# A change to a kernel

A Trainium2 kernel in raw Bass. Each change is traced through the code before it is run; then its result is given, and at the end why.

## The inputs

From the reference program:

~~~python
kernel_name = 'mk_recurrent_d1_jaxref_r4_e15d0d'
_drawn_inputs = setup_inputs
def setup_inputs(seed: int=0):
    np.random.seed(seed)
    _w = jnp.asarray
    def _L0_attn_setup():
        import jax, jax.numpy as jnp
        import numpy as np
        import math
        N_EMBD = 256
        N_HEAD = 16
        HEAD_DIM = N_EMBD // N_HEAD
        BLOCK_SIZE = 512
        ROPE_BASE = 10000.0
        B, T = (4, 512)
        def _rope_cache(n_pos):
            theta = 1.0 / ROPE_BASE ** (jnp.arange(0, HEAD_DIM, 2, dtype=jnp.float32) / HEAD_DIM)
            idx_theta = jnp.arange(n_pos, dtype=jnp.float32)[:, None] * theta[None, :]
            return (jnp.cos(idx_theta), jnp.sin(idx_theta))
        def _apply_rope(x):
            cos, sin = _rope_cache(x.shape[1])
            cos = cos[None, :, None, :]
            sin = sin[None, :, None, :]
            xs = x.reshape(*x.shape[:-1], HEAD_DIM // 2, 2)
            x0, x1 = (xs[..., 0], xs[..., 1])
            out = jnp.stack([x0 * cos - x1 * sin, x1 * cos + x0 * sin], axis=-1)
            return out.reshape(x.shape)
        key = jax.random.key(seed)
        ks = jax.random.split(key, 5)
        x = jax.random.normal(ks[0], (B, T, N_EMBD), dtype=jnp.float32)
        s1 = 1.0 / math.sqrt(N_EMBD)
        W_attn = jax.random.uniform(ks[1], (N_EMBD, 3 * N_EMBD), jnp.float32, -s1, s1)
        b_attn = jax.random.uniform(ks[2], (3 * N_EMBD,), jnp.float32, -s1, s1)
        W_proj = jax.random.uniform(ks[3], (N_EMBD, N_EMBD), jnp.float32, -s1, s1)
        b_proj = jax.random.uniform(ks[4], (N_EMBD,), jnp.float32, -s1, s1)
        return {'x': x, 'W_attn': W_attn, 'b_attn': b_attn, 'W_proj': W_proj, 'b_proj': b_proj}
    _L0_attn_in = _L0_attn_setup()
    def _L0_ffn_setup():
        import jax, jax.numpy as jnp
        import numpy as np
        DIM = 256
        HIDDEN = 768
        SCALE = 1.0 / 127.0
        def _dequant(w_int, dtype):
            return w_int.astype(dtype) * jnp.asarray(SCALE, dtype)
        key = jax.random.key(seed)
        k_x, k_g, k_u, k_d = jax.random.split(key, 4)
        x = jax.random.normal(k_x, (4, 512, DIM), dtype=jnp.float32)
        w_gate = jax.random.randint(k_g, (HIDDEN, DIM), -127, 128, dtype=jnp.int32)
        w_up = jax.random.randint(k_u, (HIDDEN, DIM), -127, 128, dtype=jnp.int32)
        w_down = jax.random.randint(k_d, (DIM, HIDDEN), -127, 128, dtype=jnp.int32)
        return {'x': x, 'w_gate': w_gate, 'w_up': w_up, 'w_down': w_down}
    _L0_ffn_in = _L0_ffn_setup()
    _d = {'L0_attn_x': _L0_attn_in['x'], 'L0_attn_W_attn': _L0_attn_in['W_attn'], 'L0_attn_b_attn': _L0_attn_in['b_attn'], 'L0_attn_W_proj': _L0_attn_in['W_proj'], 'L0_attn_b_proj': _L0_attn_in['b_proj'], 'L0_ffn_w_gate': _L0_ffn_in['w_gate'], 'L0_ffn_w_up': _L0_ffn_in['w_up'], 'L0_ffn_w_down': _L0_ffn_in['w_down']}
    _x0 = _d['L0_attn_x']
    _d['L0_attn_x'] = jax.random.normal(jax.random.fold_in(jax.random.key(seed), 1), (8, 1024, 256), dtype=_x0.dtype)
    del _x0
    return _d
def setup_inputs(seed=0):
    import zlib
    import numpy as np
    out = dict(_drawn_inputs(seed))
    spreads = {}
    factors = {}
    for name, (base, spread) in spreads.items():
        noise = np.random.default_rng([zlib.crc32(name.encode()), seed]).standard_normal(out[name].shape)
        drawn = base * np.exp(spread * noise) if base else spread * noise
        out[name] = jnp.asarray(drawn.astype(out[name].dtype))
    for name, factor in factors.items():
        out[name] = (out[name] * factor).astype(out[name].dtype)
    return out
~~~

## The kernel

This version passes the check below. Parts that the changes do not touch are left out, as marked.

~~~python
import numpy as np
import concourse.bass as bass
from concourse import mybir
from contextlib import ExitStack
B, T, C, H, D, HID = 8, 1024, 256, 16, 16, 768
P = 128
TT = T // P
GROUPS, GH = 4, 4
STEPS = 9
MIXED = 2
CH = 512
PARTS = 3
MROW = PARTS * D
LOW_ROW = (2, 1)
TROW = MROW
MAXROW = TROW + TT
FAR = 65504.0
SIDE = 64
LEAD = 12
NST, NRING, NSET = 3, 4, 3
# ... lines 21 to 31 left out
def width(qc, kb):
    return (qc + 1) * CH - max(qc * CH, kb * P)
def placed(n):
    found, at = [], 0
    for qc, kb in BLOCKS[n]:
        found.append((qc, kb, at))
        at += width(qc, kb)
    assert at == CH
    return found
# ... lines 41 to 44 left out
def item_segments():
# ... lines 46 to 48 left out
    found = {}
    for n, kinds in enumerate(ITEMS):
        for half, kind in enumerate(kinds):
            c, p = rest[kind].pop(0)
            found[n, half] = {"A": [(4 * c + 2, c * CH, 3 * P, p), (4 * c, c * CH, P, p)],
                              "B": [(4 * c + 1, c * CH, 2 * P, k) for k in range(2)],
                              "E": [(4 * c + 3, c * CH, 4 * P, p)],
                              "F": [(c, 0, CH, p)]}[kind]
    assert not any(rest.values())
    return found
SEGMENTS = item_segments()
TASKS = {
    0: [("DN", 1, 2), ("YS", 3, 0), ("YS", 3, 1)],
    1: [("XC", 0), ("UPG", 0, 0)],
    2: [("V", 0, 1), ("LNS", 0)],
    3: [("XC", 1), ("YG", 1), ("DN", 1, 3)],
    4: [("YR", 1), ("LNS", 1), ("UPG", 0, 1), ("UPU", 0, 0)],
    5: [("LNS", 2), ("UPU", 0, 1), ("YB", 1), ("YC", 1), ("V", 1, 1), ("LNS", 3)],
    6: [("LNR",), ("V", 1, 0)],
    7: [("UPG", 0, 2), ("YN", 1, 0), ("MT", 1), ("YS", 0, 0), ("YN", 1, 1)],
    8: [("UPU", 0, 2)],
    9: [("LNA", 1), ("UPG", 0, 3)],
    10: [("UPU", 0, 3), ("LNA", 2)],
    11: [("LNA", 5), ("UPG", 0, 4)],
    12: [("FP", 0)],
    13: [("UPU", 0, 4)],
    14: [("YS", 0, 1), ("UPG", 0, 5), ("UPU", 0, 5)],
    15: [("LNA", 6), ("LNA", 3), ("FP", 1), ("LNA", 7), ("FP", 2), ("LNA", 4), ("LNA", 0)],
    16: [("UPG", 1, 0), ("MT", 2)],
    17: [("YS", 1, 0), ("TX", 0, 1), ("TX", 0, 0), ("TX", 1, 1), ("UPG", 1, 1)],
# ... lines 79 to 82 left out
    22: [("YR", 0), ("UPU", 1, 0), ("UPU", 1, 1)],
    23: [("UPG", 1, 2)],
    24: [("YB", 0), ("QK", 1, 1, 0), ("YC", 0), ("UPU", 1, 2)],
    25: [("FP", 3), ("MT", 3)],
    26: [("UPG", 1, 3), ("UPU", 1, 3)],
    27: [("YS", 2, 0), ("YN", 0, 0), ("UPG", 1, 4)],
    28: [("YS", 2, 1), ("UPU", 1, 4)],
    29: [("UPG", 1, 5)],
    30: [("YN", 0, 1), ("UPU", 1, 5)],
# ... lines 92 to 97 left out
SLOTS = GROUPS * STEPS
PRO_LN = [("LNS", p) for p in range(4)] + [("LNR",)] + [("LNA", tt) for tt in range(TT)]
FRONT = sorted([e for e, found in SEGMENTS.items() if all(t < 4 for t, _, _, _ in found)],
               key=lambda e: any(p for _, _, _, p in SEGMENTS[e]))
# ... lines 102 to 107 left out
def beside(items, tasks, each):
    found = []
    while items or tasks:
        found += tasks[:1] + items[:each]
        items, tasks = items[each:], tasks[1:]
    return found
# ... lines 114 to 123 left out
END_FROM = 16
END_TASKS = {
    9: [("YT", 0, 0)],
    15: [("YT", 1, 0), ("YT", 0, 1)],
    16: [("MT", 2), ("UPG", 1, 0)],
    17: [("FP", 3)],
    18: [("DN", 0, 0)],
    19: [("UPG", 1, 1), ("DN", 0, 1), ("YT", 1, 1), ("DN", 0, 2)],
    20: [("DN", 0, 3)],
    21: [("UPU", 1, 0)],
    22: [("UPU", 1, 1)],
    24: [("UPU", 1, 2)],
    25: [("UPG", 1, 2), ("UPG", 1, 3), ("UPU", 1, 3), ("MT", 3), ("UPG", 1, 4), ("UPU", 1, 4)],
    26: [("YT", 2, 0), ("UPG", 1, 5), ("UPU", 1, 5)],
# ... lines 138 to 144 left out
    return task[0] in ("LNS", "LNR", "LNA", "TX", "QK") or task[0] == "YS" and task[1] < 3 \
        or task[0] in PAIR and task[1] == 0 or task in (("V", 0, 0), ("MT", 0))
# ... lines 147 to 149 left out
def tasks_at(kind, slot):
    found = [] if kind == "last" and slot >= END_FROM else TASKS.get(slot, [])
    found = found + END_TASKS.get(slot, []) * (kind == "last")
    return [t for t in found if not (kind == "first" and of_last(t)) and not (kind == "last" and of_next(t))]
def has_max(kind, slot):
    return kind != "last" or slot + LEAD < SLOTS
LAG = {
    "scalar": {"TX": 0, "QD": 0, "QK": 0, "UPG": 0, "UPU": 0, "V": 0, "DN": 0, "FT": 0, "FP": 0, "MT": 0},
    "vector": {"TX": 0, "QK": 0, "UPG": 0, "DN": 0, "FT": 0, "YT": 0, "LNS": 0, "BP": 0, "YR": 1},
    "gpsimd": {"LNR": 2, "LNA": 0, "XC": 1, "UPU": 2, "HI": 4, "LO": 4, "FP": 2, "FP_G": 2, "FP_X": 4, "YN": 1, "YH": 1, "YL": 2},
    "sync": {"QK": 2, "MT": 0, "FP": 5, "YS": 0, "YG": 0, "YB": 0, "YC": 1},
}
PART_OF = {"HI": "UPU", "LO": "UPU", "FP_G": "FP", "FP_X": "FP", "YH": "YN", "YL": "YN"}
def parts_at(engine, kind, slot, half):
    found = []
    for name, late in sorted(LAG[engine].items(), key=lambda item: -item[1]):
        at = 2 * slot + half - late
        if at >= 0 and at % 2 == 0:
            found += [(name,) + t[1:] for t in tasks_at(kind, at // 2) if t[0] == PART_OF.get(name, name)]
    return found
def parts_of(engine, tasks):
    return [(name,) + t[1:] for t in tasks for name in LAG[engine] if t[0] == PART_OF.get(name, name)]
for _lags in LAG.values():
    for _slot, _tasks in list(TASKS.items()) + list(END_TASKS.items()):
        for _t in _tasks:
            for _name, _late in _lags.items():
                assert _t[0] != PART_OF.get(_name, _name) or 2 * _slot + _late < 2 * SLOTS, _t
# ... lines 177 to 180 left out
def names_of(kind, t):
    if t[0] == "MX":
        return (0, 1)
    return () if t[0] in ("LNS", "LNR", "LNA", "XC", "YS") + PAIR else ("",)
ORDER = {"pro": PRO, "epi": EPI}
for _kind in ("first", "mid", "last"):
    ORDER[_kind] = [t for slot in range(SLOTS)
                    for t in maxima_at(_kind, slot, 0) + tasks_at(_kind, slot) + maxima_at(_kind, slot, 1)]
class Tally:
    def __init__(self, events):
        self.seen = {k: [e for t in ORDER[k] for e in events(k, t)] for k in ORDER}
        n = {k: len(v) for k, v in self.seen.items()}
        self.base = {"pro": 0, "first": n["pro"], "mid": n["pro"] + n["first"]}
        self.each = n["mid"]
        self.base["last"] = self.base["mid"] + (B - 2) * self.each
        self.base["epi"] = self.base["last"] + n["last"]
    def at(self, kind, i, event):
        k = self.base[kind] + self.seen[kind].index(event) + 1
        return k + (i - 1) * self.each if kind == "mid" else k
def bank_uses():
    of = {}
    for kind in ORDER:
        n = 0
        for t in ORDER[kind]:
            for name in names_of(kind, t):
                of[kind, t, name] = n % NRING
                n += 1
    return of
BANK = bank_uses()
HID_SCALE = 0.25 * OUT_UNIT * QSCALE ** 3
NEWTON = 3
SCALE_STEPS = 14
RSTD_STEPS = 2 + 4 * NEWTON
LN_EACH = 2 * TT + RSTD_STEPS
USES = [Tally(lambda k, t, b=b: [(t, name) for name in names_of(k, t) if BANK[k, t, name] == b])
        for b in range(NRING)]
BY = {name: Tally(lambda k, t, name=name: [t] if t[0] in name.split("+") else [])
      for name in ("TX", "QD", "QK", "UPG+DN", "UPG", "UPU", "LNA", "YT", "FT", "FP", "MT")}
def body_before(kind, i):
    return {"pro": None, "first": ("pro", 0), "mid": ("first", 0) if i == 1 else ("mid", i - 1), "last": ("mid", B - 2),
            "epi": ("last", B - 1)}[kind]
def last_max(kind, i, t):
    u = 0 if kind == "pro" else t[1] or GROUPS
    return kind, i, [e for e in ORDER[kind] if e[0] == "MX" and max_of(kind, 0, e[1])[0] == u][-1]
def tanh_before(kind, i, task):
    k = BY["UPG+DN"].seen[kind].index(task) - 2
    if k >= 0:
        return kind, i, BY["UPG+DN"].seen[kind][k]
    before = body_before(kind, i)
    return None if before == ("pro", 0) else before + (BY["UPG+DN"].seen[before[0]][k],)
def th_buffer(kind, task):
    return BY["UPG+DN"].seen[kind].index(task) % 2
def pair_unit(i, g):
    return 4 * (i - (g == GROUPS - 1)) + g
def pairs_before(i, kt):
    return 2 * (i - kt) + kt
def pair_units(i, kt):
    return 4 * (i - kt) + 2 * kt + 2
def pair_number(i, kt, qc):
    return 4 * (i - kt) + 2 * kt + qc + 1
def turned(kind, task):
    return kind == "epi" or task[-1] == "end"
def own_batch(i, task):
    return i if task[-1] == "end" else i - 1
def mt_before(kind, i, task):
    g = task[1]
    if g != 1:
        return kind, i, ("MT", (g - 1) % GROUPS)
    return body_before(kind, i) + (("MT", 0),)
def ln_number(kind, i):
# ... lines 251 to 260 left out
def build_program(nc, x, w_attn, b_attn, w_proj, b_proj, w_gate_t, w_up_t, w_down_t, rope_cos, rope_sin, out):
# ... lines 262 to 265 left out
    parts_dram = nc.dram_tensor("parts_scratch", (2, 2, P, PARTS, T), fp16).ap()
    x_tiles = x.rearrange("b (t p) c -> b p t c", p=P)
    out_tiles = out.rearrange("b (t p) c -> b p t c", p=P)
    with ExitStack() as ctx:
        def sb(name, shape, dt):
            return ctx.enter_context(nc.sbuf_tensor(name, shape, dt))
        def sem(name):
            return ctx.enter_context(nc.semaphore(name))
        w16 = sb("w16", [P, 2, 2, 3 * C], fp16)
        w_pr = sb("w_pr", [P, 2, C], fp32)
        w_ga = sb("w_ga", [P, 2, HID], bf16)
        w_up = sb("w_up", [P, 2, HID], bf16)
        w_dn = sb("w_dn", [P, HID // P, C], bf16)
        b_four = sb("b_four", [4, P], fp32)
        cos_four = sb("cos_four", [4, SIDE], fp32)
        sin_four = sb("sin_four", [4, SIDE], fp32)
        b_tmp = sb("b_tmp", [4, 4, SIDE], fp32)
# ... lines 283 to 296 left out
        tri = sb("tri", [P, CH], fp32)
        parts = sb("parts", [P, 2, 2, T], fp16)
        xn = sb("xn", [P, TT, C], fp32)
        xh = sb("xh", [P, 2, T], fp16)
        xl = sb("xl", [P, 2, T], fp16)
        xh1 = sb("xh1", [P, 2, CH], fp16)
        xl1 = sb("xl1", [P, 2, CH], fp16)
# ... lines 304 to 306 left out
        pexp = sb("pexp", [P, NSET * GH, CH], fp32)
        yT = sb("yT", [P, 2, CH], fp32)
        yn = sb("yn", [P, TT, C], fp32)
        yp, rb = (yn[:, 4 * k:4 * k + 4, :].rearrange("p (q t) c -> p q (t c)", q=2) for k in range(2))
        ynT = sb("ynT", [P, 2, 2, 2, CH], fp16)
# ... lines 312 to 319 left out
        hT = sb("hT", [P, 2, HID // P, CH], fp16)
        th = sb("th", [P, 2, CH], fp32)
        ga = sb("ga", [P, 2, CH], fp32)
        ups = sb("ups", [P, 2, CH], fp32)
        hf = sb("hf", [P, 2, CH], fp32)
# ... lines 325 to 345 left out
        high_of = [th[:, u, 0:CH // 2].bitcast(fp16) for u in range(2)]
        bv_wide = ga[:, 0, 0:2 * P].rearrange("p (k n) -> p k n", k=2)
        st = ctx.enter_context(nc.psum_tensor("st", [P, NST, CH], fp32))
        ring = ctx.enter_context(nc.psum_tensor("ring", [P, NRING, CH], fp32))
        acc = ctx.enter_context(nc.psum_tensor("acc", [P, CH], fp32))
        x_in = sem("x_in")
        x_first = [sem(f"x_first{h}") for h in range(2)]
        w_in = {n: sem("w_in_" + n) for n in ("attn", "rope", "bias", "proj", "gate", "up", "down", "bias_v", "rest",
                                              "bias_two", "rope_four")}
        w_ready = sem("w_ready")
        w_high = sem("w_high")
        w_low = sem("w_low")
        w_chain = sem("w_chain")
        b_chain = sem("b_chain")
        b_turned = sem("b_turned")
        b_spread = sem("b_spread")
        b_dir_chain = sem("b_dir_chain")
        pick_ready = sem("pick_ready")
        low_chain = sem("low_chain")
        wide_high = sem("wide_high")
        wide_low = sem("wide_low")
        warm_ready = sem("warm_ready")
        qd_high = sem("qd_high")
        kc_in = sem("kc_in")
        kr_in = sem("kr_in")
        sub_done = sem("sub_done")
        bv_ready = sem("bv_ready")
        pr_high = sem("pr_high")
        pr_low = sem("pr_low")
        yt_high = sem("yt_high")
        bp_chain = sem("bp_chain")
        const_ready = sem("const_ready")
        ones_ready = sem("ones_ready")
        ln_chain = sem("ln_chain")
        xn_ready = sem("xn_ready")
        xh_ready = sem("xh_ready")
        xc_done = sem("xc_done")
        ring_ready = [sem(f"ring_ready{b}") for b in range(NRING)]
        ring_free = [sem(f"ring_free{b}") for b in range(NRING)]
        qk_high = sem("qk_high")
        k_const = sem("k_const")
        scale_chain = sem("scale_chain")
        wmax_turned = sem("wmax_turned")
        nb_ready = sem("nb_ready")
        parts_out = [sem("q_parts_out"), sem("k_parts_out")]
        stack_in = [sem(f"stack_in{g}") for g in range(GROUPS)]
        mp_chain = sem("mp_chain")
        mrow_in = [sem(f"mrow_in{g}") for g in range(GROUPS)]
        st_ready = sem("st_ready")
        exp_done = sem("exp_done")
        tri_done = sem("tri_done")
        tri_ready = sem("tri_ready")
        pv_done = sem("pv_done")
        acc_out = sem("acc_out")
        yrec_ready = sem("yrec_ready")
        y_moved = [sem(f"y_moved{q}") for q in range(2)]
        sums_in = sem("sums_in")
        inv_ready = sem("inv_ready")
        inv_out = sem("inv_out")
        rb_in = sem("rb_in")
        y_scaled = sem("y_scaled")
        y_high = sem("y_high")
        y_low = sem("y_low")
        const0 = sem("const0")
        th_ready = sem("th_ready")
        h_full = sem("h_full")
        h_high = sem("h_high")
        h_low = sem("h_low")
# ... lines 414 to 422 left out
        def turn(eng, we, wo, cos, sin, tmp, chain, base=0, scale=None):
            for dst, a, b in ((tmp[0], we, cos), (tmp[1], wo, sin), (tmp[2], wo, cos), (tmp[3], we, sin)):
                if scale is None:
                    last = eng.tensor_tensor(dst, a, b, ALU.mult)
                else:
                    last = eng.scalar_tensor_tensor(out=dst, in0=a, scalar=scale, in1=b, op0=ALU.mult, op1=ALU.mult)
            last.then_inc(chain, 1)
# ... lines 430 to 432 left out
        def wide(part, which, kt, cols):
            rows = w_wide[:, part, which, kt, :, :].rearrange("p q (a n) -> p (q a) n", a=2)[:, :, 0:MROW]
            return (rows.rearrange("p q (d r) -> p q d r", r=PARTS),
# ... lines 436 to 459 left out
        def bank(kind, task, name=""):
            return BANK[kind, task, name]
        def use(kind, i, task, name=""):
            return USES[bank(kind, task, name)].at(kind, i, (task, name))
        def wait_ready(eng, kind, i, task, name=""):
            eng.wait_ge(ring_ready[bank(kind, task, name)], use(kind, i, task, name))
        def wait_done(eng, kind, i, task, name=""):
            eng.wait_ge(ring_free[bank(kind, task, name)], use(kind, i, task, name))
        def load_stack(eng, pause, i, g, which, stores):
# ... lines 469 to 472 left out
            rows = parts_dram[g // 2, which, 64 * (g % 2):64 * (g % 2) + 64, :, :]
            sides = rows.rearrange("(p a d) r n -> a (d r) p n", a=2, d=D)
            for a in range(2):
                eng.dma_start(stack[SIDE * a:SIDE * a + MROW, g, :, :], sides[a]).then_inc(stack_in[g], 16)
        def rows_of_maxima(eng, g, sides):
            for a in sides:
                for part in range(2):
                    row = SIDE * a + MAXROW + part
                    first = 2 * TT * (2 * a + part)
                    eng.dma_start(q_st[row:row + 1, g, :, :].rearrange("o p (t n) -> o (p t) n", t=TT),
                                  mT[first:first + 2 * TT, :]).then_inc(mrow_in[g], 16)
        def run(engine, body, prologue, epilogue):
            prologue()
            body("first", 0)
            for i in range(1, B - 1):
                body("mid", i)
            body("last", B - 1)
# ... lines 490 to 497 left out
        def _(sp):
# ... lines 499 to 522 left out
            def lasting_rows(g0, g1, done):
                for stack, source, n in ((q_st, q_rows, TT), (k_st, k_rows, TT + 2)):
                    for a in range(2):
                        row = SIDE * a + TROW
# ... lines 527 to 534 left out
            def store_out(kind, i, t):
                tp = t[1]
                buf = tp % 2
                if kind == "epi":
# ... lines 539 to 544 left out
            def move_y(i, g, qc):
# ... lines 546 to 551 left out
                sp.dma_start(sums_dram[GH * (g % 2):GH * (g % 2) + GH, qc * CH:qc * CH + CH], yT[D:P:32, qc, :]).then_inc(y_moved[qc], 16)
# ... lines 553 to 571 left out
            def task(kind, i, t):
                if t[0] == "YS":
                    move_y(i, *t[1:])
                if t[0] == "YG":
                    gather_sums(i, *t[1:])
                if t[0] == "YB":
                    store_inverse(i, *t[1:])
                if t[0] == "YC":
                    spread_inverse(i, *t[1:])
                if t[0] == "QK":
                    _, hf_, which, c = t
                    if t == [u for u in BY["QK"].seen[kind] if u[1:3] == (hf_, which)][-1]:
                        store_parts(kind, i, hf_, which)
                        if hf_ == 0 and t == [u for u in BY["QK"].seen[kind] if u[1] == 0][-1]:
                            for g in range(2):
                                load_stacks(i + 1, g, 2 * i + 3)
                if t[0] == "MT":
                    store_maxima(kind, i, t[1])
                if t[0] == "FP":
                    store_out(kind, i, t)
                    if kind == "last" and t == ("FP", 3):
                        load_xo(i, 0)
                        load_xo(i, 1)
                    if t[1] < 2:
                        load_xo(own_batch(i, t), t[1] + 2)
            def prologue():
# ... lines 598 to 601 left out
                sp.dma_start(cos_four[:, :], rope_cos[0:1, :].rearrange("o (t n) -> (o t) n", n=SIDE))\
                    .then_inc(w_in["rope_four"], 16)
                sp.dma_start(sin_four[:, :], rope_sin[0:1, :].rearrange("o (t n) -> (o t) n", n=SIDE))\
# ... lines 605 to 629 left out
            def body(kind, i):
                for slot in range(SLOTS):
                    for half in range(2):
                        if half == 0 and slot == 0:
                            load_stacks(i, 2, 2 * i + 2)
                            if kind != "last":
# ... lines 636 to 638 left out
                            if kind != "first":
# ... lines 640 to 645 left out
            def epilogue():
                for t in parts_of("sync", EPI):
                    task("epi", B, t)
# ... lines 649 to 652 left out
        def _(pe):
            def take(kind, i, task, name=""):
                b = bank(kind, task, name)
                wait(pe, ring_free[b], use(kind, i, task, name) - 1)
                return ring[:, b, :], ring_ready[b]
            def scores(i, g, n, p):
# ... lines 659 to 662 left out
                for qc, kb, at in placed(n):
                    w = width(qc, kb)
                    q0 = (qc + 1) * CH - w
                    for a in range(2):
# ... lines 667 to 669 left out
                        rows = slice(SIDE * a, SIDE * a + MAXROW + 2)
                        mm = nc.tensor.matmul(st[:, (GH * n + 2 * p + a) % NST, at:at + w],
                                              k_st[rows, g, p, kb * P:(kb + 1) * P],
                                              q_st[rows, g, p, q0:q0 + w], start=True, stop=True)
                        if at + w == CH:
                            mm.then_inc(st_ready, 1)
            def maxima(kind, i, slot, half):
                _, g, s = max_of(kind, i, slot)
                t_ring = ("MX", slot, half)
                found = SEGMENTS[s, half]
                if (s, half) == (0, 0) and (kind, g) != ("pro", 0):
                    batch_of = 0 if kind == "pro" else i + (slot + LEAD) // SLOTS
# ... lines 682 to 686 left out
                for k, (t, k0, w, p) in enumerate(found):
                    for a in range(2):
                        if k == 0:
                            dst, ready = take(kind, i, t_ring, a)
                        else:
                            b = bank(kind, t_ring, a)
                            dst, ready = ring[:, b, :], ring_ready[b]
                        rows = slice(SIDE * a, SIDE * a + (MROW if whole else MAXROW))
                        mm = nc.tensor.matmul(dst[:, at:at + w], q_st[rows, g, p, t * P:(t + 1) * P],
                                              k_st[rows, g, p, k0:k0 + w], start=k == 0,
                                              stop=k == len(found) - 1)
                        if k == len(found) - 1:
                            mm.then_inc(ready, 1)
                    at += w
            def values(i, g, n):
# ... lines 702 to 708 left out
                found = value_blocks(n)
                for k, (m, block_) in enumerate(found):
                    qc, kb, at = placed(m)[block_]
                    w = width(qc, kb)
                    for j in range(GH):
                        mm = nc.tensor.matmul(acc[32 * j:32 * j + D + 1, CH - w:CH], v_pad[:, kb, GH * g + j, :],
                                              pexp[:, GH * (m % NSET) + j, at:at + w],
                                              start=k == 0 and n in (0, MIXED + 1),
                                              stop=k == len(found) - 1 and n in (MIXED, STEPS - 1))
                mm.then_inc(pv_done, 1)
            def products(dst, pairs):
                for k, (left, right) in enumerate(pairs):
                    mm = nc.tensor.matmul(dst, left, right, start=k == 0, stop=k == len(pairs) - 1)
                return mm
            def task(kind, i, t):
                if t[0] == "TX":
                    _, kt, c = t
                    pe.wait_ge(xn_ready, BY["LNA"].at(kind, i, [u for u in BY["LNA"].seen[kind] if u[1] // 4 == c][-1]))
                    dst, ready = take(kind, i, t)
                    for tt in range(4):
                        mm = nc.tensor.transpose(dst[:, tt * P:(tt + 1) * P],
                                                 xn[:, 4 * c + tt, kt * P:(kt + 1) * P], ident[:, :])
                    mm.then_inc(ready, 1)
                if t[0] == "QK":
                    _, hf_, which, c = t
# ... lines 734 to 736 left out
                    dst, ready = take(kind, i, t)
                    cols = slice(which * C + hf_ * P, which * C + hf_ * P + P)
                    toks = slice(c * CH, (c + 1) * CH)
                    products(dst, [pair for kt in range(2)
                                   for pair in ((w16[:, 0, kt, cols], xh[:, kt, toks]), (w16[:, 0, kt, cols], xl[:, kt, toks]),
                                                (w16[:, 1, kt, cols], xh[:, kt, toks]))]).then_inc(ready, 1)
                if t[0] == "QD":
                    _, which, p, c = t
                    for kt in range(2):
                        wait_done(pe, kind, i, ("TX", kt, c))
                    dst, ready = take(kind, i, t)
                    toks = slice(c * CH, (c + 1) * CH)
                    high, low_ = ([w_wide[:, part, which, kt, p, :] for kt in range(2)] for part in range(2))
                    products(dst, [pair for kt in range(2)
                                   for pair in ((high[kt], xh[:, kt, toks]), (high[kt], xl[:, kt, toks]),
                                                (low_[kt], xh[:, kt, toks]))]).then_inc(ready, 1)
                if t[0] == "V":
                    _, hf_, tq = t
                    dst, ready = take(kind, i, t)
                    cols = slice(2 * C + hf_ * P, 2 * C + hf_ * P + P)
                    for tt in range(4):
                        toks = slice((4 * tq + tt) * P, (4 * tq + tt + 1) * P)
                        mm = products(dst[:, tt * P:(tt + 1) * P],
                                      [pair for kt in range(2)
                                       for pair in ((xh[:, kt, toks], w16[:, 0, kt, cols]),
                                                    (xh[:, kt, toks], w16[:, 1, kt, cols]),
                                                    (xl[:, kt, toks], w16[:, 0, kt, cols]))])
                    mm.then_inc(ready, 1)
                if t[0] in ("UPG", "UPU"):
                    _, c, m = t
                    w = w_ga if t[0] == "UPG" else w_up
                    if t == ("UPG", 1, 0):
                        pe.wait_ge(xc_done, 2 * (i + 1))
                    dst, ready = take(kind, i, t)
                    high, low = (xh1, xl1) if c else (xh, xl)
                    products(dst, [(w[:, kt, m * P:(m + 1) * P], xpart[:, kt, 0:CH])
                                   for kt in range(2) for xpart in (high, low)]).then_inc(ready, 1)
                if t[0] == "DN":
                    c, tt = t[1:3]
                    if tt == 0:
                        pe.wait_ge(h_low, BY["UPU"].at(kind, i, ("UPU", c, HID // P - 1)))
                    dst, ready = take(kind, i, t)
                    products(dst[:, 0:C], [(hT[:, low, m, tt * P:(tt + 1) * P], w_dn[:, m, :])
                                           for m in range(HID // P) for low in range(2)]).then_inc(ready, 1)
                if t[0] == "YT":
                    _, yg, qc = t
                    pe.wait_ge(acc_out, 2 * (4 * (B - 1) + yg) + qc + 1)
                    dst, ready = take(kind, i, t)
                    for tt in range(4):
                        mm = nc.tensor.transpose(dst[:, tt * P:(tt + 1) * P], yT[:, qc, tt * P:(tt + 1) * P],
                                                 ident[:, :])
                    mm.then_inc(ready, 1)
                if t[0] == "FT":
# ... lines 790 to 794 left out
                    dst, ready = take(kind, i, t)
                    for kt in range(2):
                        for t2 in range(2):
                            mm = nc.tensor.transpose(dst[:, kt * 2 * P + t2 * P:kt * 2 * P + (t2 + 1) * P],
                                                     yn[:, 2 * tp + t2, kt * P:(kt + 1) * P], ident[:, :])
                    mm.then_inc(ready, 1)
                if t[0] == "FP":
                    tp = t[1]
                    if turned(kind, t):
                        wait_done(pe, kind, i, ("FT",) + t[1:])
                    else:
                        pe.wait_ge(y_low, pair_number(i, 1, tp // 2))
                    dst, ready = take(kind, i, t)
                    for t2 in range(2):
                        first = 2 * P * (tp % 2) + t2 * P
                        toks = slice(first, first + P)
                        mm = products(dst[:, t2 * C:(t2 + 1) * C],
                                      [pair for kt in range(2)
                                       for pair in ((ynT[:, tp // 2, 0, kt, toks], w_pr16[:, 0, kt, :]),
                                                    (ynT[:, tp // 2, 0, kt, toks], w_pr16[:, 1, kt, :]),
                                                    (ynT[:, tp // 2, 1, kt, toks], w_pr16[:, 0, kt, :]))])
                    mm.then_inc(ready, 1)
                if t[0] == "MT":
                    pe.wait_ge(mp_chain, 3 * BY["MT"].at(kind, i, t))
                    dst, ready = take(kind, i, t)
                    nc.tensor.transpose(dst[0:2 * GH * TT, :].bitcast(fp16)[:, 0:P],
                                        mx_p[:, :, :, :, :].rearrange("p a s j t -> p (a s j t)"), ident16[:, :])\
                        .then_inc(ready, 1)
                if t[0] == "BP":
                    pe.wait_ge(bv_ready, 1)
                    pe.wait_ge(w_in["proj"], 16)
                    dst, ready = take(kind, i, t)
# ... lines 827 to 832 stand in the diff
                nc.tensor.transpose(st[0:4, 0, 0:P], w_top[:, :], ident[:, :]).then_inc(wmax_turned, 1)
                pe.wait_ge(scale_chain, 6)
                pe.wait_ge(ones_ready, 1)
                nc.tensor.matmul(st[:, 1, 0:4], ones4[:, :], diag4[:, :], start=True, stop=True)\
                    .then_inc(wmax_turned, 1)
                pe.wait_ge(b_turned, 1)
                nc.tensor.transpose(st[:, 2, 0:4], b_four[:, :], ident[0:4, 0:4]).then_inc(b_spread, 1)
                pe.wait_ge(pick_ready, 2)
                pe.wait_ge(b_dir_chain, 1)
                for p in range(2):
                    mm = nc.tensor.matmul(st[:, 1, 8 + 2 * p:10 + 2 * p], pick[:, p, :],
                                          b_qk[:, :].rearrange("p (w h) -> p w h", h=2)[:, :, 0], start=True, stop=True)
                mm.then_inc(b_spread, 1)
                for t in PRO_IN:
                    task("pro", 0, t)
                for t in PRO_QD:
                    pe.wait_ge(wide_high, 2 * t[1] + 2)
                    pe.wait_ge(wide_low, 2 * t[1] + 2)
                    task("pro", 0, t)
                for t in PRO_MX:
                    if t == ("MX",) + FRONT[0]:
                        pe.wait_ge(sub_done, SUBS.index(("QD", 1, 0, 0)) + 1)
                    if t == ("MX",) + FRONT[2]:
                        pe.wait_ge(sub_done, SUBS.index(("QD", 1, 1, 0)) + 1)
                    if t == ("MX",) + BACK[0]:
                        pe.wait_ge(sub_done, SUBS.index(("QD", 1, 1, 1)) + 1)
                    if t == ("V", 0, 0):
                        pe.wait_ge(w_high, 3)
                        pe.wait_ge(w_low, 3)
                    if t[0] == "MX":
                        maxima("pro", 0, t[1], t[2])
                    else:
                        task("pro", 0, t)
                pe.wait_ge(w_ready, 3)
                pe.wait_ge(pr_low, 1)
                wait_done(pe, "pro", 0, ("V", 0, 0))
            def body(kind, i):
                for slot in range(SLOTS):
                    g, n = divmod(slot, STEPS)
                    for half in range(2):
                        scores(i, g, n, half)
# ... lines 874 to 881 stand in the diff
                            values(i - 1, GROUPS - 1, STEPS - 1)
            def epilogue():
                values(B - 1, GROUPS - 1, STEPS - 1)
                for t in EPI:
                    task("epi", B, t)
            run(pe, body, prologue, epilogue)
        @block.scalar
        def _(act):
            def exps(i, g, n, p):
                step = STEPS * (4 * i + g) + n
                if p == 0:
                    wait(act, pv_done, step - NSET + 1 + (n == MIXED + NSET))
                for j in (2 * p, 2 * p + 1):
                    act.wait_ge(st_ready, GH * step + j + 1)
                    nc.scalar.activation(pexp[:, GH * (n % NSET) + j, :], st[:, (GH * n + j) % NST, :], ACT.Exp,
                                         scale=1.0 / (QK_SCALE * np.sqrt(D))).then_inc(exp_done, 1)
            def copy_acc(i, g, qc):
                act.wait_ge(pv_done, STEPS * (4 * i + g) + (MIXED + 1 if qc == 0 else STEPS))
                if i < B - 1 or g == 0:
                    wait(act, y_moved[qc], 16 * (GH + 1) * (4 * i + g))
                nc.scalar.activation(yT[:, qc, :], acc[:, :], ACT.Copy).then_inc(acc_out, 1)
            def wait_th(kind, i, t):
                before = tanh_before(kind, i, t)
                if before:
                    wait_done(act, *before)
            def task(kind, i, t):
                b = bank(kind, t)
                src = ring[:, b, :]
                wait_ready(act, kind, i, t)
                if t[0] == "TX":
                    _, kt, c = t
                    if kind != "pro" and c == 1:
                        act.wait_ge(xc_done, 2 * (i + 1))
                    nc.scalar.activation(xh[:, kt, c * CH:(c + 1) * CH], src, ACT.Copy).then_inc(xh_ready, 1)
                if t[0] == "QD":
                    _, which, p, c = t
# ... lines 918 to 923 left out
                if t[0] == "QK":
                    _, hf_, which, c = t
# ... lines 926 to 928 left out
                    nc.scalar.activation(parts[:, which, 0, c * CH:(c + 1) * CH], src, ACT.Identity, bias=bias)\
# ... lines 930 to 934 left out
                if t[0] == "V":
                    _, hf_, tq = t
# ... lines 937 to 939 left out
                if t[0] == "UPG":
# ... lines 941 to 943 left out
                if t[0] == "UPU":
                    wait(act, h_full, BY["UPU"].at(kind, i, t) - 2)
# ... lines 946 to 950 left out
                if t[0] == "FT":
                    toks = slice(2 * P * (t[1] % 2), 2 * P * (t[1] % 2) + 2 * P)
# ... lines 953 to 963 left out
            def prologue():
# ... lines 965 to 974 left out
                for which in range(2):
                    cols = slice(which * C, which * C + C)
                    act.wait_ge(w_chain, 2 * which + 2)
                    nc.scalar.activation(w16[:, 0, :, cols], w_qkv[:, :, cols], ACT.Copy).then_inc(w_high, 1)
                    for kt in range(2):
                        dst, four = wide(0, which, kt, w_qkv[:, kt, which * C:which * C + SIDE])
                        nc.scalar.activation(dst, four, ACT.Copy).then_inc(wide_high, 1)
# ... lines 982 to 999 left out
            def body(kind, i):
                for slot in range(SLOTS):
                    g, n = divmod(slot, STEPS)
                    for half in range(2):
                        exps(i, g, n, half)
                        if half == 0 and n == 1 and (g > 0 or kind != "first"):
# ... lines 1006 to 1010 left out
            def epilogue():
                copy_acc(B - 1, GROUPS - 1, 1)
                for t in parts_of("scalar", EPI):
                    if t[0] != "FP":
                        task("epi", B, t)
            run(act, body, prologue, epilogue)
        @block.vector
        def _(dve):
            def max_take(kind, i, slot, half):
                _, g, s = max_of(kind, i, slot)
                t_ring = ("MX", slot, half)
                par = g % 2
                found = SEGMENTS[s, half]
                if (kind, t_ring) == ("pro", ("MX",) + FRONT[0]):
                    dve.wait_ge(tri_ready, 1)
                for a in range(2):
# ... lines 1027 to 1029 left out
                    for t, k0, w, p in found:
                        dst = mx_b[:, par, a, p, t - 4:t - 3] if k0 else mx_a[:, par, a, p, t:t + 1]
                        src = ring[:, b, at:at + w]
                        if k0 + w == (t + 1) * P:
                            top_ = nc.vector.tensor_tensor_reduce(
                                out=src, in0=src, in1=tri[:, CH - w:CH], scale=1.0, scalar=NEG,
                                op0=ALU.add, op1=ALU.max, accum_out=dst)
                        else:
                            top_ = nc.vector.reduce_max(dst, src, AX.X)
# ... lines 1039 to 1066 left out
            def task(kind, i, t):
# ... lines 1068 to 1075 left out
                if t[0] == "TX":
                    _, kt, c = t
                    cols = slice(c * CH, (c + 1) * CH)
                    dve.wait_ge(xh_ready, BY["TX"].at(kind, i, t))
                    nc.vector.tensor_tensor(xl[:, kt, cols], src, xh[:, kt, cols], ALU.subtract)\
                        .then_inc(ring_free[b], 1)
                if t[0] == "QK":
                    _, hf_, which, c = t
                    dve.wait_ge(qk_high, BY["QK"].at(kind, i, t))
                    part = parts[:, which, :, c * CH:(c + 1) * CH]
# ... lines 1086 to 1089 left out
                if t[0] == "UPG":
                    dve.wait_ge(th_ready, BY["UPG+DN"].at(kind, i, t))
                    wait(dve, h_full, BY["UPG"].at(kind, i, t) - 2)
                    nc.vector.scalar_tensor_tensor(out=ga[:, t[2] % 2, :], in0=th[:, th_buffer(kind, t), :], scalar=1.0,
                                                   in1=src, op0=ALU.add, op1=ALU.mult).then_inc(ring_free[b], 1)
                if t[0] == "DN":
                    c, tt = t[1:3]
                    dve.wait_ge(th_ready, BY["UPG+DN"].at(kind, i, t))
                    if kind != "first" and tt == 0:
# ... lines 1099 to 1102 left out
                if t[0] == "FT":
                    dve.wait_ge(yt_high, BY["FT"].at(kind, i, t))
                    toks = slice(2 * P * (t[1] % 2), 2 * P * (t[1] % 2) + 2 * P)
                    nc.vector.tensor_tensor(ynT[:, t[1] // 2, 1, :, toks], src.rearrange("p (k n) -> p k n", k=2),
                                            ynT[:, t[1] // 2, 0, :, toks], ALU.subtract).then_inc(ring_free[b], 1)
                if t[0] == "YT":
                    _, yg, qc = t
# ... lines 1110 to 1181 left out
            def weights_low(which):
                cols = slice(which * C, which * C + C)
# ... lines 1184 to 1190 left out
            def prologue():
# ... lines 1192 to 1238 left out
                for t in PRO_QD + PRO_MX:
# ... lines 1240 to 1245 left out
                    elif t[0] not in ("QD", "QK"):
# ... lines 1247 to 1251 left out
            def body(kind, i):
                for slot in range(SLOTS):
                    for half in range(2):
                        for m in maxima_at(kind, slot, half):
                            max_take(kind, i, m[1], m[2])
                        if half == 0 and slot + 1 < SLOTS:
                            for t in tasks_at(kind, slot + 1):
# ... lines 1259 to 1262 left out
            def finish(t):
                tp = t[1]
                k = BY["FP"].at("epi", B, t)
                b = bank("epi", t)
# ... lines 1267 to 1269 left out
                wait_ready(dve, "epi", B, t)
# ... lines 1271 to 1282 left out
            def epilogue():
                for t in parts_of("vector", EPI):
                    task("epi", B, t)
# ... lines 1286 to 1290 left out
        def _(pool):
# ... lines 1292 to 1298 left out
            def task(kind, i, t):
# ... lines 1300 to 1305 left out
                if t[0] == "XC":
                    if kind != "first":
                        wait_ready(pool, *body_before(kind, i), ("UPU", 1, HID // P - 1))
# ... lines 1309 to 1311 left out
                    dst, src = ((xh1, xh), (xl1, xl))[t[1]]
                    nc.gpsimd.tensor_copy(dst[:, :, :], src[:, :, CH:T]).then_inc(xc_done, 1)
                if t[0] == "UPU":
                    _, c, m = t
                    k = BY["UPU"].at(kind, i, t)
                    u = m % 2
                    wait_done(pool, kind, i, ("UPG", c, m))
# ... lines 1319 to 1321 left out
                if t[0] == "HI":
                    _, c, m = t
                    pool.wait_ge(h_full, BY["UPU"].at(kind, i, ("UPU", c, m)))
                    nc.gpsimd.tensor_copy(hT[:, 0, m, :], hf[:, m % 2, :]).then_inc(h_high, 1)
                if t[0] == "LO":
                    _, c, m = t
                    pool.wait_ge(h_high, BY["UPU"].at(kind, i, ("UPU", c, m)))
                    nc.gpsimd.tensor_tensor(hT[:, 1, m, :], hf[:, m % 2, :], hT[:, 0, m, :], ALU.subtract)\
                        .then_inc(h_low, 1)
                if t[0] in ("YN", "YH", "YL"):
                    _, kt, qc = t
# ... lines 1333 to 1368 left out
            def prologue():
# ... lines 1370 to 1379 left out
                pool.memset(w_wide[:, :, :, :, :, :].rearrange("p s w k q (a n) -> p (s w k q a) n", a=2)[:, :, MROW:SIDE], 0.0)
# ... lines 1381 to 1387 left out
                for which in range(2):
                    m = low_at[:, which, :].rearrange("p (a d) -> p a d", d=D)
                    pool.affine_select(out=m, in_=m, compare_op=ALU.not_equal, fill=1.0, base=-LOW_ROW[which],
                                       pattern=[[-SIDE, 2], [-PARTS, D]], channel_multiplier=1).then_inc(pick_ready, 1)
# ... lines 1392 to 1407 left out
                pool.affine_select(out=tri[:, CH - P:CH], in_=tri[:, CH - P:CH], compare_op=ALU.is_ge, fill=NEG,
# ... lines 1409 to 1412 left out
                for which in range(2):
                    pool.wait_ge(w_low, which + 1)
                    for kt in range(2):
                        dst, four = wide(1, which, kt, w16[:, 1, kt, which * C:which * C + SIDE])
                        nc.gpsimd.tensor_copy(dst, four).then_inc(wide_low, 1)
                def sub(t):
                    k = SUBS.index(t)
                    wait_done(pool, "pro", 0, t)
                    if t[0] == "QD":
                        _, which, p, c = t
                        nc.gpsimd.tensor_tensor((q_st, k_st)[which][:, 0, p, c * CH:(c + 1) * CH], full_of[k % 2],
                                                high_of[k % 2], ALU.subtract).then_inc(sub_done, 1)
                    else:
                        _, hf_, which, c = t
                        part = parts[:, which, :, c * CH:(c + 1) * CH]
# ... lines 1428 to 1432 left out
                for name, w in (("gate", w_ga), ("up", w_up), ("down", w_dn)):
# ... lines 1434 to 1440 left out
            def body(kind, i):
                for slot in range(SLOTS):
                    for half in range(2):
                        if half == 0 and (slot > 0 or kind != "first"):
                            before = slot - 1 if slot else SLOTS - 1
# ... lines 1446 to 1455 left out
def kernel(**inputs):
# ... lines 1457 to 1477 left out
    for name, a in arrays.items():
        a = np.ascontiguousarray(a)
        maps[f"in_{name}"] = a
        args.append(nc.dram_tensor(f"in_{name}", a.shape, _mybir.dt.from_np(a.dtype), kind="ExternalInput").ap())
# ... lines 1482 to 1486 left out
~~~

## The check

Each version is built for the chip and then run in the instruction-level simulator with its race detector on. The run must end, and the outputs must be finite and agree with the reference within bounds. A version can fail by a data race, a semaphore race, a deadlock, NaN or inf, wrong values, a read of memory that it has not written, or a refusal by the build. The simulator fills memory that was never written with NaN and refuses most reads of bytes that still belong to an earlier tile. The race detector takes semaphore waits and drains, with what follows from them, as order. Queue order serves between TensorE's matmuls and transposes, except in the row-tile case below; on another engine it does not order a compute instruction's write after an earlier compute instruction's read, whatever the distance. It also counts as data races, when nothing orders them, two engines on one PSUM bank and 32-partition quadrant, reads included; two matmuls from different row tiles of one tiling mode into one bank and quadrant; and two Pool instructions in which different Q7 cores both read or both write the same 16 partitions, the cores being counted from each operand's start partition. A wait on an engine's compute instruction covers its earlier compute instructions. Most reads of SBUF or PSUM bytes last written under another tensor's name are refused, padding included.

## Change 1, to the kernel above

~~~diff
--- before.py
+++ after.py
@@ -827,6 +827,33 @@
                     for kt in range(2):
                         mm = nc.tensor.matmul(dst[:, 0:C], bv_wide[:, kt, :], w_pr[:, kt, :], start=kt == 0, stop=kt == 1)
                     mm.then_inc(ready, 1)
+            def twins(kind, i, both):
+                found = []
+                for t in both:
+                    _, c, m = t
+                    if t == ("UPG", 1, 0):
+                        pe.wait_ge(xc_done, 2 * (i + 1))
+                    dst, ready = take(kind, i, t)
+                    w = w_ga if t[0] == "UPG" else w_up
+                    found.append((dst, ready, [(w[:, kt, m * P:(m + 1) * P], xpart[:, kt, 0:CH])
+                                               for kt in range(2) for xpart in ((xh1, xl1) if c else (xh, xl))]))
+                for turn_ in range(2):
+                    for k in range(4):
+                        for a, (dst, ready, pairs) in enumerate(found):
+                            rows = slice(SIDE * (a ^ turn_), SIDE * (a ^ turn_) + SIDE)
+                            left, right = pairs[k]
+                            mm = nc.tensor.matmul(dst, left[rows], right[rows], start=(turn_, k) == (0, 0),
+                                                  stop=(turn_, k) == (1, 3))
+                            if (turn_, k) == (1, 3):
+                                mm.then_inc(ready, 1)
+            def tasks(kind, i, found):
+                while found:
+                    if len(found) > 1 and all(t[0] in ("UPG", "UPU") for t in found[:2]):
+                        twins(kind, i, found[:2])
+                        found = found[2:]
+                    else:
+                        task(kind, i, found[0])
+                        found = found[1:]
             def prologue():
                 pe.wait_ge(const_ready, 1)
                 pe.wait_ge(scale_chain, 3)
@@ -874,8 +901,7 @@
                         for m in maxima_at(kind, slot, half):
                             maxima(kind, i, m[1], m[2])
                         if half == 0:
-                            for t in tasks_at(kind, slot):
-                                task(kind, i, t)
+                            tasks(kind, i, [t for t in tasks_at(kind, slot) if names_of(kind, t)])
                         elif slot > 0:
                             values(i, *divmod(slot - 1, STEPS))
                         elif kind != "first":
~~~

### Trace

1. The diff, hunk by hunk.
- Hunk 1a adds `twins`: two UPG/UPU tasks are taken together. Each K=128 matmul of `products` becomes two K=64 matmuls on `rows` 0:64 or 64:128 of `w_ga`/`w_up` and `xh`/`xl`/`xh1`/`xl1`. It touches two `ring` banks, `ring_free`, `ring_ready` and `xc_done`.
- Hunk 1b adds `tasks`: adjacent UPG/UPU pairs go to `twins`, everything else to `task`.
- Hunk 2 calls `tasks` in the TensorE body, with the list filtered by `names_of`.

2. The filter. `names_of` returns `()` for LNS, LNR, LNA, XC, YS and `PAIR`. The printed TensorE `task` acts only on TX, QK, QD, V, UPG, UPU, DN, YT, FT, FP, MT and BP, each of which calls `take`, and `take` needs a `BANK` entry, which exists only for tasks with a name. No dropped task issued TensorE work in the printed branches. The definition of `PAIR` is left out.

3. Which pairs form in a "mid" body, from the printed slots.
- Slot 4: `("UPG",0,1), ("UPU",0,0)`.
- Slot 14: `("UPG",0,5), ("UPU",0,5)`.
- Slot 22: `("UPU",1,0), ("UPU",1,1)`.
- Slot 26: `("UPG",1,3), ("UPU",1,3)`.
- Slots 5, 7, 16, 17 and 24 have a V, MT, TX or QK as the named neighbour, so no pair forms.

In "last", slot 25 gives (UPG 1 2, UPG 1 3), (UPU 1 3 then MT, single), (UPG 1 4, UPU 1 4). Slot 21 holds one task. Slot 26 gives (UPG 1 5, UPU 1 5) after YT. Slots 18 to 21 and 31 to 35 of `TASKS` are left out. `of_last` is left out too; the earliest printed pair is slot 4.

4. Are the two banks distinct? `bank_uses` advances `n` once per name in `ORDER`, and unnamed tasks do not advance it. Two tasks adjacent in the filtered list therefore get banks `n % 4` and `(n+1) % 4`. The two groups each have a whole bank, so one `start=True` cannot clear the bits of the other group.

5. Can the earlier second `take` deadlock? Before, the wait `ring_free[b] >= use - 1` for the second task came after the first task's matmuls; now it comes before them. The previous user of that bank is four names back, hence three names before the first task. For slot 14 those are MX names of slot 13 half 1 or slot 14 half 0. Their `ring_ready` increments are already issued. MX banks are read by `max_take` on VectorE, which for a given half runs before that half's task parts. The DVE does not need the pair's `ring_ready` to get there. In "last" slot 25, `has_max` is false (25 + 12 = 37 > 36), so the names run UPG 1 2, UPG 1 3, UPU 1 3, MT 3, UPG 1 4, UPU 1 4. The second `take` of the last pair waits for UPG 1 3 to be freed, and UPG 1 3 was completed by the first pair. Its free waits on `h_full >= k - 2`, which comes from UPU 1 1 of slot 22. No cycle shows in the printed lines; several consumer lines are left out.

6. Semaphore counts. Each task still increments its `ready` once, on its matmul at `(turn_, k) == (1, 3)`. The `xc_done` wait is kept for `("UPG",1,0)`. Counts in `USES` are unchanged.

7. Values. For `a = 0`, turn 0 sums rows 0:64 over the four pairs and turn 1 sums rows 64:128. For `a = 1` the halves come in the other order. Each output receives all 8 half products, with `start` only on the first. The sum equals the old one up to fp32 order. Operands: `left` is [64, 128] bf16, `right` is [64, 512] fp16, both starting at partition 0 or both at 64; the dtypes are the ones `products` used. The output is [128, 512] fp32, one bank. The Trainium skill, TensorE: Matmul & The Clock Gate, states that the row tile position follows from the operands' start partition, with 0 and 64 both legal. All bytes read are those that `task` read.

8. The issue sequence, with banks X (`a = 0`) and Y (`a = 1`):
- turn 0, k = 0..3: X from rows 0:64, then Y from rows 64:128.
- turn 1, k = 0..3: X from rows 64:128, then Y from rows 0:64.

Within a turn, neighbours are different row tiles in different banks, which is allowed. At the turn boundary the order is: (0,3) X rows 0:64; (0,3) Y rows 64:128; (1,0) X rows 64:128; (1,0) Y rows 0:64.

9. Is bank X written from two row tiles without order? The turn-0 matmuls write X from row tile 0; the turn-1 matmuls write X from row tile 64. All have K=64 and M=128, so they are the same tiling mode, and all cover 128 partitions, so all four quadrants overlap. Between `turn_` 0 and 1 the code has no `then_inc`, no `wait_ge` and no drain. The only increment is at (1, 3), after both. The Trainium skill, PSUM — Partial Sum Buffer, states that different row tiles cannot use one bank at the same time, that software must synchronise them, and that two such writes raise a collision or give wrong sums.

10. Can queue order be argued through the chain? (1,0) X follows (0,3) Y in row tile 64, and queue order serves between those two. But (0,3) Y is not ordered after (0,3) X, since they lie in different row tiles. So nothing carries order from (0,3) X to (1,0) X. Likewise (1,0) Y follows (0,3) X in row tile 0, but has no order against (0,3) Y in row tile 64. The check names exactly this case as a data race and excludes queue order across row tiles. The race is present in every call of `twins`, on both banks.

11. Compare the existing row-tiled code: in `scores` side `a` writes bank `(GH*n + 2p + a) % NST`, and in `maxima` side `a` takes its own ring bank, so each use of a bank stays in one row tile. `twins` is the first place where one accumulation group mixes row tiles.

12. Weighing. The build should accept the operands (step 7), counts hold (step 6), and no deadlock appears in the printed lines (step 5). The cross-row-tile writes of steps 9 and 10 occur on every schedule, at the first pair executed, slot 4 by the printed table, at matmul (1,0). The forecast is a data race on a PSUM ring bank.

Verdict before the run: it fails with a data race (chance of passing: 7 in 100).

### Result

The version failed with a data race.

~~~text
PsumBankConflict: PSUM bank conflict (core 0): PE WRITE(ring) and the earlier PE WRITE(ring) both use PSUM bank 3, partitions 0-31, and nothing orders them: the earlier instruction is PE instruction #311 and engine PE is only synchronized with PE instructions through #294. PSUM collision: two Tensor Engine matmuls from different row tiles (stationary operands at SBUF partitions 0 and 64, tiling mode 64x128) write the same PSUM bank quadrant (partitions 0-127 and 0-127) without ordering. The PE array runs different row tiles of one tiling mode concurrently; on trn2 this is NRT error 1004 (PSUM_COLLISION) at 4 or more fp32 columns per matmul and silently wrong sums at 1-2 columns.
Prior Instruction I-2091 :  PE Matmult out=[dt.float32@ring_set:[[2048, 128], [1, 512]]] in=[dt.float16@xl_set+1024:[[2048, 64], [1, 512]], dt.bfloat16@w_ga_set+896:[[1536, 64], [1, 128]]] start_tensor_calc=False stop_tensor_calc=False tile_size=(64, 128) tile_position=(0, 0) 
Current Instruction I-2093 :  PE Matmult out=[dt.float32@ring_set:[[2048, 128], [1, 512]]] in=[dt.float16@xh_set+131072:[[2048, 64], [1, 512]], dt.bfloat16@w_ga_set+98432:[[1536, 64], [1, 128]]] start_tensor_calc=False stop_tensor_calc=False tile_size=(64, 128) tile_position=(64, 0) 
~~~

## Trying a fix

Steps 9 and 10 found this fault. The prior `xl_set+1024` with `w_ga_set+896` is (0, 3) of `("UPG", 0, 1)`; the current `xh_set+131072` with `w_ga_set+98432` is its (1, 0). PSUM bank 3 is bank X; a completion wait between turns is needed.

~~~diff
--- before.py
+++ after.py
@@ -398,4 +398,5 @@
         pv_done = sem("pv_done")
         acc_out = sem("acc_out")
+        twin_half = sem("twin_half")
         yrec_ready = sem("yrec_ready")
         y_moved = [sem(f"y_moved{q}") for q in range(2)]
@@ -828,4 +829,5 @@
                         mm = nc.tensor.matmul(dst[:, 0:C], bv_wide[:, kt, :], w_pr[:, kt, :], start=kt == 0, stop=kt == 1)
                     mm.then_inc(ready, 1)
+            twin_calls = []
             def twins(kind, i, both):
                 found = []
@@ -839,4 +841,7 @@
                                                for kt in range(2) for xpart in ((xh1, xl1) if c else (xh, xl))]))
                 for turn_ in range(2):
+                    if turn_ == 1:
+                        twin_calls.append(both)
+                        pe.wait_ge(twin_half, len(twin_calls))
                     for k in range(4):
                         for a, (dst, ready, pairs) in enumerate(found):
@@ -845,4 +850,6 @@
                             mm = nc.tensor.matmul(dst, left[rows], right[rows], start=(turn_, k) == (0, 0),
                                                   stop=(turn_, k) == (1, 3))
+                            if (turn_, k, a) == (0, 3, 1):
+                                mm.then_inc(twin_half, 1)
                             if (turn_, k) == (1, 3):
                                 mm.then_inc(ready, 1)
~~~

The last matmul of turn 0 raises `twin_half`, and the wait covers the earlier matmuls of both banks, so turn 1 may swap row tiles. Each `twins` call adds one increment and one wait for exactly that count, and the bodies are unrolled in Python, so the counts match. The wait needs only matmuls already issued, hence no deadlock. The risks left are one more semaphore and a fault in unprinted consumers that the race hid. Chance of passing: 88 in 100.

The patched version passed the check.

The pass confirms the cause: one completion wait on `twin_half` between the turns orders both banks. It cures the fault, and the pairing and the K=64 split stay. The overlap of turn 1 with the end of turn 0 is given up. The run does not show how a chip behaves, since the patched version was not run on one.

## Why change 1 failed

The rule comes from the message and from the Trainium skill, PSUM — Partial Sum Buffer: matmuls from different row tiles of one tiling mode may not write one bank and quadrant without software ordering. Before the change, `products` kept each accumulation group in one row tile at K=128, where queue order serves.

A chip is exposed too: that page gives error 1004 from 4 fp32 columns, and these matmuls write 512 (not run).

The trace in hindsight. Steps 9 and 10 decided it, and step 12 placed the first pair at slot 4, as the run bore out.

Steps 2 and 3 rested on the unprinted `PAIR` and `of_last`, and step 5 on unprinted consumer lines. The patched version keeps both `take` calls ahead of the matmuls and the K=64 split, so its pass settles the deadlock doubt of step 5 and the values of step 7 for the simulator. The race on bank Y from step 10 was not reported; the same wait removes it.

To carry over. When a change puts matmuls into different row tiles, such as K=64 halves at partitions 0 and 64, list for each PSUM bank and quadrant which row tile writes it at each step. Wherever the row tile changes on one bank and quadrant between matmuls of one tiling mode, look for a drain or a wait, direct or through another engine, that covers the completion of the earlier matmuls before the next one, since queue order does not serve there.
